# A change to a kernel

A Trainium2 kernel in raw Bass. Each change is traced through the code before it is run; then its result is given, and at the end why.

## The inputs

From the reference program:

~~~python
kernel_name = 'mk_xattn_ffn_d1_seqx_r4_d82c39'
~~~

The reference program's inputs, by name, type and shape:

~~~text
x: float32 [2, 1024, 256]
ctx_1024: float32 [2, 77, 256]
_lenS2: int32 [2]
L0_xattn_Wq: float32 [256, 256]
L0_xattn_Wk: float32 [256, 256]
L0_xattn_Wv: float32 [256, 256]
L0_xattn_Wo: float32 [256, 256]
L0_ffn_centroids: float32 [16, 256]
L0_ffn_expert_biases: float32 [16]
L0_ffn_Wr: float32 [16, 256, 256]
L0_ffn_br: float32 [16, 256]
L0_ffn_Ws: float32 [2, 256, 256]
L0_ffn_bs: float32 [2, 256]
~~~

## The kernel

This version passes the check below. Parts that the changes do not touch are left out, as marked.

~~~python
import numpy as np
from contextlib import ExitStack
import concourse.bass as bass
from concourse import mybir
BATCH, SEQ, D, HEADS, NKEYS = 2, 1024, 256, 16, 77
DH = D // HEADS
EXPERTS, SHARED, TOPK = 16, 2, 2
P = 128
TOKENS = BATCH * SEQ
TILES = TOKENS // P
DC = D // P
GROUP = 32
BANKS = P // GROUP
PAIRKEYS = 2 * NKEYS
ROWS = HEADS * NKEYS
FRONT = P // 2
REST = NKEYS - FRONT
PAIRS, OCTS = HEADS // 2, 2
RESTROWS = HEADS // OCTS * REST
CH = PAIRS + OCTS
GROUPS = [(0, 4), (4, 8), (8, CH)]
EPS = 1e-5
REGION = TOKENS + P
DUMMY = EXPERTS * REGION
ROW = D + 1
YROWS = TOPK * TOKENS
PADROW = YROWS
LISTS = 4 * -(-(YROWS // P + EXPERTS - 1) // 4)
WHOLE = 2.0 ** 23
HANDOVER = 10
_COLS, _n = {}, 0
for _name, _w in (("ident", P), ("before", P), ("headmask", 2), ("key", NKEYS),
                  ("frontkey", 1), ("fronthead", 2), ("restkey", 1), ("resthead", HEADS // OCTS), ("expert", EXPERTS), ("region", EXPERTS),
                  ("upto", EXPERTS * EXPERTS), ("list", 1), ("listrow", 1), ("ids", TILES * TOPK)):
    _COLS[_name] = (_n, _n + _w)
    _n += _w
NCONST = _n
def _constants():
    c = np.zeros((P, NCONST), np.float32)
    p = np.arange(P)
    def put(name, a):
        c[:, slice(*_COLS[name])] = a
    put("ident", np.eye(P))
    put("before", p[:, None] < p[None, :])
    put("headmask", (p[:, None] // DH % 2 == np.arange(2)[None, :]) / np.sqrt(DH))
    put("key", np.arange(NKEYS)[None, :])
    put("frontkey", (p % FRONT)[:, None])
    put("fronthead", p[:, None] // FRONT == np.arange(2)[None, :])
    put("restkey", (FRONT + p % REST)[:, None])
    put("resthead", p[:, None] // REST == np.arange(HEADS // OCTS)[None, :])
    put("expert", np.arange(EXPERTS)[None, :])
    put("region", np.arange(EXPERTS)[None, :] * REGION)
    e = np.arange(EXPERTS)
    put("upto", (e[None, :] <= e[:, None]).reshape(1, -1))
    put("list", p[:, None])
    put("listrow", p[:, None] * P)
    put("ids", (p[:, None, None] + P * np.arange(TILES)[None, :, None]
                + TOKENS * np.arange(TOPK)[None, None, :]).reshape(P, -1))
    return c
def build(nc, x_in, ctxT_in, lens_in, wq_in, wk_in, wv_in, wo_in, centT_in, ebias_in, wrT_in, br_in,
          wsT_in, bs_in, const_in, out):
    f32, bf16, i32, u32 = mybir.dt.float32, mybir.dt.bfloat16, mybir.dt.int32, mybir.dt.uint32
    ALU, ACT, AX = mybir.AluOpType, mybir.ActivationFunctionType, mybir.AxisListType
    ds = bass.ds
    lists = nc.dram_tensor("lists", [DUMMY + P, ROW], f32, kind="Internal").ap()
    y_dram = nc.dram_tensor("y", [YROWS, D], f32, kind="Internal").ap()
    with ExitStack() as ctx:
        def sb(name, shape, dt=f32):
            return ctx.enter_context(nc.sbuf_tensor(name, shape, dt))
        def pb(name, shape):
            return ctx.enter_context(nc.psum_tensor(name, shape, f32))
        def sem(name):
            return ctx.enter_context(nc.semaphore(name))
        const = sb("const", [P, NCONST])
        x = sb("x", [P, TILES, D])
        wq, wk, wv, wo = (sb(n, [P, DC, D]) for n in ("wq", "wk", "wv", "wo"))
        ws = sb("ws", [P, SHARED, DC, D])
        wsr = sb("wsr", [P, DC, D])
        cent = sb("cent", [P, DC, EXPERTS])
        ebias = sb("ebias", [P, EXPERTS])
        bsr = sb("bsr", [P, SHARED, D])
        brow = sb("brow", [P, D])
        wr = sb("wr", [P, DC, EXPERTS * D])
        br = sb("br", [P, EXPERTS * D])
        ctxT = sb("ctxT", [P, DC, BATCH, NKEYS])
        ctxfront = sb("ctxfront", [P, DC, BATCH, P])
        ctxrest = sb("ctxrest", [P, DC, BATCH, RESTROWS])
        lens = sb("lens", [P, BATCH], i32)
        lensf = sb("lensf", [P, BATCH])
        empty = sb("empty", [P, BATCH])
        lenkeep = sb("lenkeep", [P, BATCH])
        valid = sb("valid", [P, BATCH, NKEYS])
        filler = sb("filler", [P, BATCH, NKEYS])
        frontmask = sb("frontmask", [P, BATCH, 2])
        restmask = sb("restmask", [P, BATCH, HEADS // OCTS])
        kT = sb("kT", [P, BATCH, NKEYS])
        kTm = sb("kTm", [P, BATCH, NKEYS])
        kTf = sb("kTf", [P, BATCH, NKEYS])
        kblock = sb("kblock", [P, BATCH, DC, PAIRKEYS])
        vfront = sb("vfront", [P, BATCH, PAIRS, 2, DH])
        vrest = sb("vrest", [P, BATCH, OCTS, HEADS // OCTS, DH])
        onefront = sb("onefront", [P, BATCH, 2, DH])
        onerest = sb("onerest", [P, BATCH, HEADS // OCTS, DH])
# ... lines 104 to 127 left out
        NR = 4
# ... lines 129 to 153 left out
        NL, NY, NU = 16, 8, 4
# ... lines 155 to 160 left out
        S = pb("S", [P, BANKS, 512])
        T = pb("T", [P, 4, P])
        A = pb("A", [P, 4, P])
        B = pb("B", [P, 512])
        O = pb("O", [P, 512])
# ... lines 166 to 169 left out
        sums = [T[:, :, :].rearrange("p a n -> p (a n)"), A[:, :, :].rearrange("p a n -> p (a n)"), B[:, :], O[:, :]]
        def cst(name, parts=P):
            return const[0:parts, slice(*_COLS[name])]
        ident = cst("ident")
        names = ("const", "len", "ctx", "wk", "wv", "wq", "wo", "ws", "bsr", "cent", "ebias", "wr", "br")
        arrived = {n: sem("arrived_" + n) for n in names}
        x_arrived = [sem(f"x_arrived{g}") for g in range(4)]
        pool_set, dve_chain = sem("pool_set"), sem("dve_chain")
        veps_ready, rstd_ready, veps2_ready, rstd2_ready = sem("veps_ready"), sem("rstd_ready"), sem("veps2_ready"), sem("rstd2_ready")
        stats2_ready, shift_ready, shift2_ready = sem("stats2_ready"), sem("shift_ready"), sem("shift2_ready")
        norm2_ready, rank_taken = sem("norm2_ready"), sem("rank_taken")
        id_ready = sem("id_ready")
        rep_ready = sem("rep_ready")
        kproj, kproj_taken, kblock_ready = sem("kproj"), sem("kproj_taken"), sem("kblock_ready")
        vproj, vblock_ready, wsr_ready = sem("vproj"), sem("vblock_ready"), sem("wsr_ready")
        norm_ready, ln1_ready, xn_ready, xT_psum, xT_ready = sem("norm_ready"), sem("ln1_ready"), sem("xn_ready"), sem("xT_psum"), sem("xT_ready")
        q_psum, q_ready = sem("q_psum"), sem("q_ready")
# ... lines 187 to 206 left out
        stored = [sem(f"stored{h}") for h in range(8)]
        def coming(s):
            return s + 2 if 0 <= s and s + 2 < TILES else None
        def is_tile(t):
            return 0 <= t < TILES
        def first_row(engine, k):
            return nc.values_load(start_i[k:k + 1, 0:1], (engine,), min_val=0, max_val=DUMMY,
                                  skip_runtime_bounds_check_because="the table keeps it at most DUMMY")
        def expert_column(engine, k):
            return nc.values_load(expert_i[k:k + 1, 0:1], (engine,), min_val=0, max_val=(EXPERTS - 1) * D,
                                  skip_runtime_bounds_check_because="the table keeps it at most the last expert")
        def list_load(eng, k, row):
            if k >= NL:
                eng.wait_ge(y_sent[(k - NL) % NY], 16 * ((k - NL) // NY + 1))
            eng.dma_start(lrow[:, k % NL, :], lists[ds(row, P), :]).then_inc(l_arrived[k % NL], 16)
        def load_y(eng, g, c):
            eng.dma_start(ysum[:, 4 * g:4 * g + 4, c, :],
                          y_dram[c * TOKENS + g * 4 * P:c * TOKENS + (g + 1) * 4 * P, :]
                          .rearrange("(t p) d -> p t d", p=P)).then_inc(y_back[g], 16)
        def store(eng, h):
            g = h // 2
            eng.wait_ge(sum_ready, 3 * g + (2 if h % 2 == 0 else 3))
            if h % 2 == 1:
                eng.wait_ge(pool_sum_ready, g + 1)
            eng.dma_start(out[h * 2 * P:(h + 1) * 2 * P, :].rearrange("(t p) d -> p t d", p=P),
                          x[:, 2 * h:2 * h + 2, :]).then_inc(stored[h], 16)
        block = ctx.enter_context(nc.Block())
        @block.sync
        def _(sp):
            def load(to, of, name):
                sp.dma_start(to, of).then_inc(arrived[name], 16)
            load(ctxT[:, :, :, :], ctxT_in.rearrange("(c p) b k -> p c b k", p=P), "ctx")
            load(wk[:, :, :], wk_in.rearrange("(c p) n -> p c n", p=P), "wk")
            load(lens[:, :], lens_in.rearrange("(o b) -> o b", o=1).to_broadcast([P, BATCH]), "len")
            load(wv[:, :, :], wv_in.rearrange("(c p) n -> p c n", p=P), "wv")
            load(wq[:, :, :], wq_in.rearrange("(c p) n -> p c n", p=P), "wq")
            load(wo[:, :, :], wo_in.rearrange("(c p) n -> p c n", p=P), "wo")
            for n in range(SHARED):
                sp.dma_start(ws[:, n, :, :], wsT_in[:, n, :].rearrange("(c p) n -> p c n", p=P)).then_inc(arrived["ws"], 16)
            load(bsr[:, :, :], bs_in.rearrange("(o s) n -> o s n", o=1).to_broadcast([P, SHARED, D]), "bsr")
            load(wr[:, :, :], wrT_in.rearrange("(c p) n -> p c n", p=P), "wr")
            load(br[:, :], br_in.rearrange("(o e) n -> o (e n)", o=1).to_broadcast([P, EXPERTS * D]), "br")
            sp.wait_ge(pool_set, 1)
            sp.dma_start(lists[DUMMY:DUMMY + P, :], padblock[:, 0, :]).then_inc(dummy_written, 16)
            per_expert = lists[0:DUMMY, :].rearrange("(e n) w -> e n w", e=EXPERTS)
            for t in range(TILES):
                sp.dma_start(per_expert[:, t * P:(t + 1) * P, :].rearrange("e (a r) w -> e a (r w)", r=RUN),
                             padblock[:, :, :].rearrange("p r w -> p (r w)")).then_inc(filled[t], 16)
            sp.wait_ge(dummy_written, 16)
            sp.wait_ge(table_ready, 1)
            for g in range(0, LISTS, 4):
                four = [first_row(mybir.EngineType.SP, k) for k in range(g, g + 4)]
                if g == 0:
                    for j in range(TOPK * NR):
                        sp.wait_ge(scattered[j], TILES // NR * 16)
                for k in range(g, g + 4):
                    list_load(sp, k, four[k - g])
            for j in range(NY):
                sp.wait_ge(y_sent[j], 16 * (LISTS // NY))
            for g in range(4):
                load_y(sp, g, 0)
            for h in range(1, 8, 2):
                store(sp, h)
            for h in range(8):
                sp.wait_ge(stored[h], 16)
        @block.scalar
        def _(act):
            def load_x(g):
                act.dma_start(x[:, 4 * g:4 * g + 4, :],
                              x_in[g * 4 * P:(g + 1) * 4 * P, :].rearrange("(t p) d -> p t d", p=P)
                              ).then_inc(x_arrived[g], 16)
            act.dma_start(const[:, :], const_in).then_inc(arrived["const"], 16)
            load_x(0)
            act.dma_start(cent[:, :, :],
                          centT_in.rearrange("(c p) e -> p c e", p=P)).then_inc(arrived["cent"], 16)
            act.dma_start(ebias[:, :],
                          ebias_in.rearrange("(o e) -> o e", o=1).to_broadcast([P, EXPERTS])).then_inc(arrived["ebias"], 16)
            for g in range(1, 4):
                load_x(g)
            act.wait_ge(arrived["ctx"], 16)
            keys = ctxT[:, :, :, :].rearrange("p c b k -> p (c b) k")
            nc.scalar.activation(ctxfront[:, :, :, :].rearrange("p c b (s k) -> p (c b) s k", k=FRONT),
                                 keys[:, :, 0:FRONT].unsqueeze(2).to_broadcast([P, DC * BATCH, 2, FRONT]),
                                 ACT.Copy).then_inc(rep_ready, 1)
            nc.scalar.activation(ctxrest[:, :, :, :].rearrange("p c b (h k) -> p (c b) h k", k=REST),
                                 keys[:, :, FRONT:NKEYS].unsqueeze(2).to_broadcast([P, DC * BATCH, HEADS // OCTS, REST]),
                                 ACT.Copy).then_inc(rep_ready, 1)
            def exps(t, g):
                c0, c1 = GROUPS[g]
                act.wait_ge(t_psum, 3 * t + g + 1)
                if g == 0 and t >= 2:
                    act.wait_ge(o_psum, t - 1)
                rows = P if c1 <= PAIRS else RESTROWS
                nc.scalar.activation(pT[t % 2][0:rows, c0:c1, :], T[0:rows, 0:c1 - c0, :], ACT.Exp).then_inc(p_ready, 1)
            def normalise(t):
                act.wait_ge(norm_ready, max(t + 1, 4))
                if t >= 2:
                    act.wait_ge(xT_psum, t - 1)
                nc.scalar.activation(xn[:, t % 2, :], x[:, t, :], ACT.Identity,
                                     bias=shift[:, t:t + 1], scale=rstd[:, t:t + 1]).then_inc(xn_ready, 1)
            def project_queries(t):
                act.wait_ge(xT_psum, t + 1)
                if t >= 2:
                    act.wait_ge(q_psum, t - 1)
                nc.scalar.activation(xnT[:, t % 2, :, :], A[:, DC:2 * DC, :], ACT.Copy).then_inc(xT_ready, 1)
            def take_queries(t):
                act.wait_ge(q_psum, t + 1)
                if t >= 2:
                    act.wait_ge(s_psum, t - 1)
                nc.scalar.activation(qT[:, t % 2, :, :], B[:, D:2 * D].rearrange("p (h n) -> p h n", h=DC),
                                     ACT.Copy).then_inc(q_ready, 1)
            def row(t, c):
                if t >= NR:
                    act.wait_ge(scattered[TOPK * (t % NR) + c], 16 * (t // NR))
                return nc.scalar.activation(urow[t % NR][c][:, 0:D], x[:, t, :], ACT.Identity,
                                            bias=shift2[:, t:t + 1], scale=rstd2[:, t:t + 1])
# ... lines 323 to 383 left out
        def _(pool):
            nc.gpsimd.memset(padblock[:, :, 0:D], 0.0)
            nc.gpsimd.memset(padblock[:, :, D:ROW].bitcast(i32), PADROW).then_inc(pool_set, 1)
            nc.gpsimd.memset(power[:, :], -0.5)
            nc.gpsimd.memset(ones16[:, :], 1.0)
            nc.gpsimd.memset(seen[:, :], 0.0).then_inc(pool_set, 1)
            pool.wait_ge(arrived["const"], 16)
            nc.gpsimd.tensor_copy(before16[:, :], cst("before"))
            nc.gpsimd.tensor_copy(region16[:, :], cst("region", 1))
            nc.gpsimd.tensor_copy(ids[:, :, :].rearrange("p t c -> p (t c)"), cst("ids")).then_inc(pool_set, 1)
            pool.wait_ge(pool_set, 3)
            def scale_x(t, n):
                some, q = slice(t, t + n), t
                pool.wait_ge(ln1_ready, q + n)
                nc.gpsimd.tensor_scalar(veps[:, some], mv[:, some, 1], EPS, None, ALU.add).then_inc(veps_ready, n)
                pool.wait_ge(veps_ready, q + n)
                nc.gpsimd.tensor_tensor(rstd[:, some], veps[:, some], power[:, 0:n], ALU.pow).then_inc(rstd_ready, n)
                pool.wait_ge(rstd_ready, q + n)
                nc.gpsimd.tensor_tensor(shift[:, some], mv[:, some, 0], rstd[:, some], ALU.mult).then_inc(shift_ready, n)
                pool.wait_ge(shift_ready, q + n)
                nc.gpsimd.tensor_scalar(shift[:, some], shift[:, some], -1.0, None, ALU.mult).then_inc(norm_ready, n)
            scale_x(0, 4)
            for s in range(TILES + 3):
                t = s - 1
                if is_tile(t):
                    for c in range(TOPK):
                        if t >= NR:
                            pool.wait_ge(scattered[TOPK * (t % NR) + c], 16 * (t // NR))
                        last = nc.gpsimd.tensor_copy(urow[t % NR][c][:, D:ROW].bitcast(i32), ids[:, t, c:c + 1])
                    last.then_inc(id_ready, 1)
                    pool.wait_ge(ln2_ready, t + 1)
                    one = slice(t, t + 1)
                    nc.gpsimd.tensor_scalar(veps2[:, one], mv2[:, t, 1:2], EPS, None, ALU.add).then_inc(veps2_ready, 1)
                    pool.wait_ge(veps2_ready, t + 1)
                    nc.gpsimd.tensor_tensor(rstd2[:, one], veps2[:, one], power[:, 0:1], ALU.pow).then_inc(rstd2_ready, 1)
                    pool.wait_ge(rstd2_ready, t + 1)
                    nc.gpsimd.tensor_tensor(shift2[:, one], mv2[:, t, 0:1], rstd2[:, one], ALU.mult).then_inc(shift2_ready, 1)
                    pool.wait_ge(shift2_ready, t + 1)
                    nc.gpsimd.tensor_scalar(shift2[:, one], shift2[:, one], -1.0, None, ALU.mult).then_inc(norm2_ready, 1)
                if s + 4 < TILES:
                    scale_x(s + 4, 1)
                t = s - 3
                if is_tile(t):
                    pool.wait_ge(pos_ready, t + 1)
                    pool.wait_ge(id_ready, t + 1)
                    pool.wait_ge(u_ready, t + 1)
                    pool.wait_ge(row1_ready, t + 1)
                    pool.wait_ge(filled[t], 16)
                    for c in range(TOPK):
                        nc.gpsimd.indirect_dma_start(
# ... lines 434 to 451 left out
        def _(dve):
            class Chain:
                base, n = 0, 0
            def link(ins):
                Chain.n += 1
                ins.then_inc(dve_chain, 1)
                dve.wait_ge(dve_chain, Chain.base + Chain.n)
            V = nc.vector
            dve.wait_ge(arrived["const"], 16)
            dve.wait_ge(arrived["len"], 16)
            link(V.tensor_copy(lensf[:, :], lens[:, :]))
            link(V.tensor_scalar(empty[:, :], lensf[:, :], 0.0, None, ALU.is_le))
            link(V.scalar_tensor_tensor(out=lenkeep[:, :], in0=empty[:, :], scalar=float(NKEYS), in1=lensf[:, :],
                                        op0=ALU.mult, op1=ALU.max))
            for b in range(BATCH):
                V.scalar_tensor_tensor(out=frontmask[:, b, :], in0=cst("frontkey").to_broadcast([P, 2]),
                                       scalar=lenkeep[:, b:b + 1], in1=cst("fronthead"), op0=ALU.is_lt, op1=ALU.mult)
                V.scalar_tensor_tensor(out=restmask[:, b, :], in0=cst("restkey").to_broadcast([P, HEADS // OCTS]),
                                       scalar=lenkeep[:, b:b + 1], in1=cst("resthead"), op0=ALU.is_lt, op1=ALU.mult)
                link(V.tensor_scalar(valid[:, b, :], cst("key"), lensf[:, b:b + 1], None, ALU.is_lt))
                link(V.tensor_scalar(filler[:, b, :], valid[:, b, :], -1.0, 1.0, ALU.mult, ALU.add))
                link(V.tensor_scalar(filler[:, b, :], filler[:, b, :], empty[:, b:b + 1], None, ALU.subtract))
            def ln1(t0, n):
                dve.wait_ge(x_arrived[t0 // 4], 16)
                for t in range(t0, t0 + n):
                    last = V.bn_stats(stats[:, t, :], x[:, t, :])
                link(last)
                for t in range(t0, t0 + n):
                    last = V.bn_aggr(mv[:, t, :], stats[:, t, :])
                last.then_inc(ln1_ready, n)
            ln1(0, 4)
            for c in range(DC):
                dve.wait_ge(kproj, DC)
                link(V.tensor_copy(kT[:, :, :], B[:, 256 * c:256 * c + BATCH * NKEYS].rearrange("p (b k) -> p b k", b=BATCH)))
                V.tensor_tensor(kTf[:, :, :], filler[:, :, :], kT[:, :, 0:1].to_broadcast([P, BATCH, NKEYS]), ALU.mult)
                link(V.tensor_tensor(kTm[:, :, :], valid[:, :, :], kT[:, :, :], ALU.mult))
                link(V.tensor_tensor(kTm[:, :, :], kTm[:, :, :], kTf[:, :, :], ALU.add))
                last = V.tensor_tensor(
                    kblock[:, :, c, :].rearrange("p b (h k) -> p b h k", k=NKEYS),
                    kTm[:, :, :].unsqueeze(2).to_broadcast([P, BATCH, 2, NKEYS]),
                    cst("headmask").unsqueeze(1).unsqueeze(3).to_broadcast([P, BATCH, 2, NKEYS]), ALU.mult)
                last.then_inc(kblock_ready, 1)
            for b in range(BATCH):
                V.tensor_copy(onefront[:, b, :, :], frontmask[:, b, :].unsqueeze(2).to_broadcast([P, 2, DH]))
                V.tensor_copy(onerest[0:RESTROWS, b, :, :], restmask[0:RESTROWS, b, :].unsqueeze(2)
                              .to_broadcast([RESTROWS, HEADS // OCTS, DH]))
            for b in range(BATCH):
                dve.wait_ge(vproj, b + 1)
                bank = (T[:, :, :].rearrange("p a n -> p (a n)"), O[:, :])[b]
                V.tensor_tensor(vfront[:, b, :, :, :], bank[:, 0:D].rearrange("p (i s j) -> p i s j", s=2, j=DH),
                                frontmask[:, b, :].unsqueeze(1).unsqueeze(3).to_broadcast([P, PAIRS, 2, DH]), ALU.mult)
                V.tensor_tensor(vrest[0:RESTROWS, b, :, :, :],
                                bank[0:RESTROWS, D:2 * D].rearrange("p (i h j) -> p i h j", i=OCTS, j=DH),
                                restmask[0:RESTROWS, b, :].unsqueeze(1).unsqueeze(3)
                                .to_broadcast([RESTROWS, OCTS, HEADS // OCTS, DH]), ALU.mult).then_inc(vblock_ready, 1)
            dve.wait_ge(arrived["ws"], 16 * SHARED)
            dve.wait_ge(arrived["bsr"], 16)
            link(V.tensor_tensor(wsr[:, :, :], ws[:, 0, :, :], ws[:, 1, :, :], ALU.add))
            link(V.tensor_tensor(brow[:, :], bsr[:, 0, :], bsr[:, 1, :], ALU.add))
            link(V.tensor_scalar(wsr[:, :, :], wsr[:, :, :], 1.0 / SHARED, None, ALU.mult))
            V.tensor_scalar(brow[:, :], brow[:, :], 1.0 / SHARED, None, ALU.mult)
            for c in range(DC):
                last = V.tensor_tensor(wsr[:, c, c * P:(c + 1) * P], wsr[:, c, c * P:(c + 1) * P], ident, ALU.add)
            last.then_inc(wsr_ready, 1)
            def find_max(t):
                dve.wait_ge(s_psum, t + 1)
                sc = S[:, :, 0:2 * PAIRKEYS].rearrange("p i (h k) -> p i h k", k=NKEYS)
                link(V.tensor_reduce(rowmax[:, :].rearrange("p (i h) -> p i h", i=BANKS), sc, AX.X, ALU.max))
            def subtract_max(t):
                if t >= 2:
                    dve.wait_ge(t_psum, 3 * (t - 2) + 3)
                sc = S[:, :, 0:2 * PAIRKEYS].rearrange("p i (h k) -> p i h k", k=NKEYS)
                mx = rowmax[:, :].rearrange("p (i h) -> p i h", i=BANKS).unsqueeze(3)
                for i0, i1, k0, k1, at in ((0, 2, 0, FRONT, 0), (2, 4, 0, FRONT, 4 * P), (0, 4, FRONT, NKEYS, PAIRS * P)):
                    n, w = i1 - i0, k1 - k0
                    V.tensor_tensor(
                        s_sb[t % 2][:, at:at + n * 4 * w].rearrange("p (i h k) -> p i h k", i=n, k=w),
                        sc[:, i0:i1, :, k0:k1], mx[:, i0:i1, :, :].to_broadcast([P, n, 4, w]),
                        ALU.subtract).then_inc(s_ready, 1)
            def take_shared(i):
                dve.wait_ge(ws_psum, 2 * i + 2)
                V.tensor_tensor(x[:, 2 * i:2 * i + 2, :], S[:, i % BANKS, :].rearrange("p (t d) -> p t d", d=D),
                                x[:, 2 * i:2 * i + 2, :], ALU.add).then_inc(ws_taken, 2)
            for s in range(-1, TILES + 3):
                t = s - 1
                if is_tile(t):
                    dve.wait_ge(o_psum, t + 1)
# ... lines 539 to 556 left out
                if is_tile(t):
                    V.tensor_tensor(seen[:, :], seen[:, :], chosen[:, :], ALU.add)
                    dve.wait_ge(rank_taken, t + 1)
                    with nc.allow_low_precision(reason="whole numbers below 2 to the 24, written as int32"):
                        V.tensor_reduce(pos[:, t, :], placed[:, :, :], AX.X, ALU.add).then_inc(pos_ready, 1)
                t = s - 1
                if is_tile(t):
                    dve.wait_ge(out_taken, t + 1)
                    V.bn_stats(stats2[:, :], x[:, t, :]).then_inc(stats2_ready, 1)
                    dve.wait_ge(stats2_ready, t + 1)
                    V.bn_aggr(mv2[:, t, :], stats2[:, :]).then_inc(ln2_ready, 1)
                if s >= 0 and s + 4 < TILES:
                    ln1(s + 4, 1)
                t = s - 2
                if is_tile(t):
                    dve.wait_ge(r_psum, t + 1)
                    V.tensor_tensor(logits[:, t, :], O[:, 0:EXPERTS], ebias[:, :], ALU.add).then_inc(r_taken, 1)
                if is_tile(s + 1):
                    subtract_max(s + 1)
                if is_tile(t):
# ... lines 577 to 579 left out
                    link(V.tensor_tensor(onehot[:, :, :], cst("expert").unsqueeze(1).to_broadcast([P, TOPK, EXPERTS]),
                                         idx8[:, 0:TOPK].unsqueeze(2).to_broadcast([P, TOPK, EXPERTS]), ALU.is_equal))
                    V.tensor_tensor(chosen[:, :], onehot[:, 0, :], onehot[:, 1, :], ALU.add).then_inc(chosen_ready, 1)
                if s == TILES + 1:
                    take_shared(0)
            dve.wait_ge(count_psum, 1)
            link(V.tensor_scalar(tiled[:, :], B[0:LISTS, 0:EXPERTS], (P - 1) / 2, 1.0 / P, ALU.add, ALU.mult))
# ... lines 587 to 621 left out
            for g in range(4):
# ... lines 623 to 629 left out
                for i in range(3):
                    t = 4 * g + i
                    dve.wait_ge(part_ready, 3 * g + i + 1)
                    V.scalar_tensor_tensor(out=x[:, t, :], in0=ysum[:, t, 1, :],
                                           scalar=gate[:, 1, t:t + 1], in1=part[:, i, :],
                                           op0=ALU.mult, op1=ALU.add).then_inc(sum_ready, 1)
        @block.tensor
        def _(pe):
            M = nc.tensor.matmul
            def transpose(o, i):
                return M(o, i, ident, start=True, stop=True, is_transpose=True)
            pe.wait_ge(arrived["ctx"], 16)
            pe.wait_ge(arrived["wk"], 16)
            for h in range(DC):
                for c in range(DC):
                    last = M(B[:, 256 * h:256 * h + BATCH * NKEYS], wk[:, c, h * P:(h + 1) * P],
                             ctxT[:, c, :, :].rearrange("p b k -> p (b k)"), start=(c == 0), stop=(c == DC - 1))
                last.then_inc(kproj, 1)
            pe.wait_ge(arrived["wv"], 16)
            pe.wait_ge(rep_ready, 2)
            pe.wait_ge(arrived["const"], 16)
            pe.wait_ge(pool_set, 3)
            for b in range(BATCH):
                bank = (T[:, :, :].rearrange("p a n -> p (a n)"), O[:, :])[b]
                for c in range(DC):
                    M(bank[:, 0:D], ctxfront[:, c, b, :], wv[:, c, :],
                      start=(c == 0), stop=(c == DC - 1))
                for c in range(DC):
                    last = M(bank[0:RESTROWS, D:2 * D], ctxrest[:, c, b, :], wv[:, c, :], start=(c == 0), stop=(c == DC - 1))
                last.then_inc(vproj, 1)
            def transpose_x(t):
                pe.wait_ge(xn_ready, t + 1)
                for c in range(DC):
                    last = transpose(A[:, DC + c, :], xn[:, t % 2, c * P:(c + 1) * P])
                last.then_inc(xT_psum, 1)
            def queries(t):
                pe.wait_ge(xT_ready, t + 1)
                for h in range(DC):
                    for c in range(DC):
                        last = M(B[:, D + h * P:D + (h + 1) * P], wq[:, c, h * P:(h + 1) * P],
                                 xnT[:, t % 2, c, :], start=(c == 0), stop=(c == DC - 1))
                last.then_inc(q_psum, 1)
            def scores(t):
                pe.wait_ge(q_ready, t + 1)
                if t >= 1:
                    pe.wait_ge(s_ready, 3 * t)
                for h in range(DC):
                    for i in range(BANKS):
                        rows = slice(i * GROUP, (i + 1) * GROUP)
                        last = M(S[:, i, h * PAIRKEYS:(h + 1) * PAIRKEYS], qT[rows, t % 2, h, :],
                                 kblock[rows, t // (TILES // BATCH), h, :], start=True, stop=True)
                last.then_inc(s_psum, 1)
            def transpose_scores(t, g):
                c0, c1 = GROUPS[g]
                pe.wait_ge(s_ready, 3 * t + g + 1)
                if t > 0 or g > 0:
                    pe.wait_ge(p_ready, 3 * t + g)
                for c in range(c0, c1):
                    rows = P if c < PAIRS else RESTROWS
                    at = c * P if c < PAIRS else PAIRS * P + (c - PAIRS) * RESTROWS
                    last = transpose(T[0:rows, c - c0, :], s_sb[t % 2][:, at:at + rows])
                last.then_inc(t_psum, 1)
# ... lines 692 to 710 left out
            def shared(t):
                if t >= 2 * BANKS:
                    pe.wait_ge(ws_taken, t - t % 2 - 2 * BANKS + 2)
                pe.wait_ge(uT_ready, t + 1)
                for c in range(DC):
                    last = M(S[:, t // 2 % BANKS, t % 2 * D:(t % 2 + 1) * D], uT[t][:, c, :], wsr[:, c, :], start=(c == 0), stop=(c == DC - 1))
                last.then_inc(ws_psum, 1)
            pe.wait_ge(arrived["wq"], 16)
            transpose_x(0)
            pe.wait_ge(kblock_ready, DC)
            queries(0)
            pe.wait_ge(xT_ready, 1)
            transpose_x(1)
            pe.wait_ge(q_ready, 1)
            queries(1)
            scores(0)
            pe.wait_ge(vblock_ready, BATCH)
            pe.wait_ge(arrived["wo"], 16)
            pe.wait_ge(arrived["cent"], 16)
            pe.wait_ge(pool_set, 3)
            for s in range(TILES + 3):
                n = coming(s)
# ... lines 733 to 767 left out
                if n is not None:
                    if is_tile(s - 2):
                        pe.wait_ge(uT_ready, s - 1)
                    pe.wait_ge(xT_ready, n)
                    transpose_x(n)
                t = s - 2
                if is_tile(t):
                    pe.wait_ge(uT_ready, t + 1)
# ... lines 776 to 804 left out
            AHEAD = 2
            def list_transposes(k):
                pe.wait_ge(l_arrived[k % NL], 16 * (k // NL) + 16)
                if k < 4:
                    pe.wait_ge(ws_taken, 4 + 2 * k)
                for c in range(DC):
                    last = transpose(flips[k % 4][:, c * P:(c + 1) * P], lrow[:, k % NL, c * P:(c + 1) * P])
                last.then_inc(lT_psum, 1)
# ... lines 813 to 829 left out
_OUTS = [((TOKENS, D), "float32")]
def kernel(x, ctx_1024, _lenS2, L0_xattn_Wq, L0_xattn_Wk, L0_xattn_Wv, L0_xattn_Wo, L0_ffn_centroids,
# ... lines 832 to 835 left out
    def banked(w):
        return a(w).reshape(D, BANKS, DC, GROUP).transpose(0, 2, 1, 3).reshape(D, D)
# ... lines 838 to 852 left out
    for name, v in laid.items():
        v = np.ascontiguousarray(v)
        arrays[f"in_{name}"] = v
        args.append(nc.dram_tensor(f"in_{name}", v.shape, mybir.dt.from_np(v.dtype), kind="ExternalInput").ap())
    for i, (shape, dt) in enumerate(_OUTS):
        args.append(nc.dram_tensor(f"out_{i}", shape, mybir.dt.from_np(np.dtype(dt)), kind="ExternalOutput").ap())
# ... lines 859 to 862 left out
~~~

## The check

Each version is built for the chip and then run in the instruction-level simulator with its race detector on. The run must end, and the outputs must be finite and agree with the reference within bounds. A version can fail by a data race, a semaphore race, a deadlock, NaN or inf, wrong values, a read of memory that it has not written, or a refusal by the build. The simulator fills memory that was never written with NaN and refuses most reads of bytes that still belong to an earlier tile.

## Change 1, to the kernel above

~~~diff
--- before.py
+++ after.py
@@ -29,12 +29,12 @@
 WHOLE = 2.0 ** 23
 HANDOVER = 10
 _COLS, _n = {}, 0
-for _name, _w in (("ident", P), ("before", P), ("headmask", 2), ("key", NKEYS),
-                  ("frontkey", 1), ("fronthead", 2), ("restkey", 1), ("resthead", HEADS // OCTS), ("expert", EXPERTS), ("region", EXPERTS),
+for _name, _w in (("ident", P), ("headmask", 2), ("key", NKEYS), ("frontkey", 1), ("fronthead", 2), ("restkey", 1),
+                  ("resthead", HEADS // OCTS), ("before", P), ("expert", EXPERTS), ("region", EXPERTS),
                   ("upto", EXPERTS * EXPERTS), ("list", 1), ("listrow", 1), ("ids", TILES * TOPK)):
     _COLS[_name] = (_n, _n + _w)
     _n += _w
-NCONST = _n
+NCONST, NFIRST = _n, _COLS["before"][0]
 def _constants():
     c = np.zeros((P, NCONST), np.float32)
     p = np.arange(P)
@@ -91,11 +91,11 @@
         lenkeep = sb("lenkeep", [P, BATCH])
         valid = sb("valid", [P, BATCH, NKEYS])
         filler = sb("filler", [P, BATCH, NKEYS])
+        ctxfill = sb("ctxfill", [P, DC, BATCH])
+        ctxkept = sb("ctxkept", [P, DC, BATCH, NKEYS])
+        ctxkeys = sb("ctxkeys", [P, DC, BATCH, NKEYS])
         frontmask = sb("frontmask", [P, BATCH, 2])
         restmask = sb("restmask", [P, BATCH, HEADS // OCTS])
-        kT = sb("kT", [P, BATCH, NKEYS])
-        kTm = sb("kTm", [P, BATCH, NKEYS])
-        kTf = sb("kTf", [P, BATCH, NKEYS])
         kblock = sb("kblock", [P, BATCH, DC, PAIRKEYS])
         vfront = sb("vfront", [P, BATCH, PAIRS, 2, DH])
         vrest = sb("vrest", [P, BATCH, OCTS, HEADS // OCTS, DH])
@@ -171,16 +171,17 @@
         def cst(name, parts=P):
             return const[0:parts, slice(*_COLS[name])]
         ident = cst("ident")
-        names = ("const", "len", "ctx", "wk", "wv", "wq", "wo", "ws", "bsr", "cent", "ebias", "wr", "br")
+        names = ("const", "rest", "len", "ctx", "wk", "wv", "wq", "wo", "ws", "bsr", "cent", "ebias", "wr", "br")
         arrived = {n: sem("arrived_" + n) for n in names}
-        x_arrived = [sem(f"x_arrived{g}") for g in range(4)]
+        XGROUPS = [(0, 2), (2, 4), (4, 8), (8, 12), (12, 16)]
+        x_arrived = [sem(f"x_arrived{g}") for g in range(len(XGROUPS))]
         pool_set, dve_chain = sem("pool_set"), sem("dve_chain")
         veps_ready, rstd_ready, veps2_ready, rstd2_ready = sem("veps_ready"), sem("rstd_ready"), sem("veps2_ready"), sem("rstd2_ready")
         stats2_ready, shift_ready, shift2_ready = sem("stats2_ready"), sem("shift_ready"), sem("shift2_ready")
         norm2_ready, rank_taken = sem("norm2_ready"), sem("rank_taken")
         id_ready = sem("id_ready")
         rep_ready = sem("rep_ready")
-        kproj, kproj_taken, kblock_ready = sem("kproj"), sem("kproj_taken"), sem("kblock_ready")
+        ctx_kept, kproj, kblock_ready = sem("ctx_kept"), sem("kproj"), sem("kblock_ready")
         vproj, vblock_ready, wsr_ready = sem("vproj"), sem("vblock_ready"), sem("wsr_ready")
         norm_ready, ln1_ready, xn_ready, xT_psum, xT_ready = sem("norm_ready"), sem("ln1_ready"), sem("xn_ready"), sem("xT_psum"), sem("xT_ready")
         q_psum, q_ready = sem("q_psum"), sem("q_ready")
@@ -207,6 +208,9 @@
         stored = [sem(f"stored{h}") for h in range(8)]
         def coming(s):
             return s + 2 if 0 <= s and s + 2 < TILES else None
+        def load_x(eng, g):
+            t0, t1 = XGROUPS[g]
+            eng.dma_start(x[:, t0:t1, :], x_in[t0 * P:t1 * P, :].rearrange("(t p) d -> p t d", p=P)).then_inc(x_arrived[g], 16)
         def is_tile(t):
             return 0 <= t < TILES
         def first_row(engine, k):
@@ -235,12 +239,16 @@
         def _(sp):
             def load(to, of, name):
                 sp.dma_start(to, of).then_inc(arrived[name], 16)
+            load(lens[:, :], lens_in.rearrange("(o b) -> o b", o=1).to_broadcast([P, BATCH]), "len")
             load(ctxT[:, :, :, :], ctxT_in.rearrange("(c p) b k -> p c b k", p=P), "ctx")
             load(wk[:, :, :], wk_in.rearrange("(c p) n -> p c n", p=P), "wk")
-            load(lens[:, :], lens_in.rearrange("(o b) -> o b", o=1).to_broadcast([P, BATCH]), "len")
+            load(wq[:, :, :], wq_in.rearrange("(c p) n -> p c n", p=P), "wq")
             load(wv[:, :, :], wv_in.rearrange("(c p) n -> p c n", p=P), "wv")
-            load(wq[:, :, :], wq_in.rearrange("(c p) n -> p c n", p=P), "wq")
             load(wo[:, :, :], wo_in.rearrange("(c p) n -> p c n", p=P), "wo")
+            load(cent[:, :, :], centT_in.rearrange("(c p) e -> p c e", p=P), "cent")
+            load(ebias[:, :], ebias_in.rearrange("(o e) -> o e", o=1).to_broadcast([P, EXPERTS]), "ebias")
+            load_x(sp, 3)
+            load_x(sp, 4)
             for n in range(SHARED):
                 sp.dma_start(ws[:, n, :, :], wsT_in[:, n, :].rearrange("(c p) n -> p c n", p=P)).then_inc(arrived["ws"], 16)
             load(bsr[:, :, :], bs_in.rearrange("(o s) n -> o s n", o=1).to_broadcast([P, SHARED, D]), "bsr")
@@ -271,18 +279,11 @@
                 sp.wait_ge(stored[h], 16)
         @block.scalar
         def _(act):
-            def load_x(g):
-                act.dma_start(x[:, 4 * g:4 * g + 4, :],
-                              x_in[g * 4 * P:(g + 1) * 4 * P, :].rearrange("(t p) d -> p t d", p=P)
-                              ).then_inc(x_arrived[g], 16)
-            act.dma_start(const[:, :], const_in).then_inc(arrived["const"], 16)
-            load_x(0)
-            act.dma_start(cent[:, :, :],
-                          centT_in.rearrange("(c p) e -> p c e", p=P)).then_inc(arrived["cent"], 16)
-            act.dma_start(ebias[:, :],
-                          ebias_in.rearrange("(o e) -> o e", o=1).to_broadcast([P, EXPERTS])).then_inc(arrived["ebias"], 16)
-            for g in range(1, 4):
-                load_x(g)
+            load_x(act, 0)
+            act.dma_start(const[:, 0:NFIRST], const_in[:, 0:NFIRST]).then_inc(arrived["const"], 16)
+            load_x(act, 1)
+            act.dma_start(const[:, NFIRST:NCONST], const_in[:, NFIRST:NCONST]).then_inc(arrived["rest"], 16)
+            load_x(act, 2)
             act.wait_ge(arrived["ctx"], 16)
             keys = ctxT[:, :, :, :].rearrange("p c b k -> p (c b) k")
             nc.scalar.activation(ctxfront[:, :, :, :].rearrange("p c b (s k) -> p (c b) s k", k=FRONT),
@@ -299,7 +300,7 @@
                 rows = P if c1 <= PAIRS else RESTROWS
                 nc.scalar.activation(pT[t % 2][0:rows, c0:c1, :], T[0:rows, 0:c1 - c0, :], ACT.Exp).then_inc(p_ready, 1)
             def normalise(t):
-                act.wait_ge(norm_ready, max(t + 1, 4))
+                act.wait_ge(norm_ready, t - t % 2 + 2 if t < 4 else t - t % 4 + 4)
                 if t >= 2:
                     act.wait_ge(xT_psum, t - 1)
                 nc.scalar.activation(xn[:, t % 2, :], x[:, t, :], ACT.Identity,
@@ -387,7 +388,7 @@
             nc.gpsimd.memset(power[:, :], -0.5)
             nc.gpsimd.memset(ones16[:, :], 1.0)
             nc.gpsimd.memset(seen[:, :], 0.0).then_inc(pool_set, 1)
-            pool.wait_ge(arrived["const"], 16)
+            pool.wait_ge(arrived["rest"], 16)
             nc.gpsimd.tensor_copy(before16[:, :], cst("before"))
             nc.gpsimd.tensor_copy(region16[:, :], cst("region", 1))
             nc.gpsimd.tensor_copy(ids[:, :, :].rearrange("p t c -> p (t c)"), cst("ids")).then_inc(pool_set, 1)
@@ -402,7 +403,8 @@
                 nc.gpsimd.tensor_tensor(shift[:, some], mv[:, some, 0], rstd[:, some], ALU.mult).then_inc(shift_ready, n)
                 pool.wait_ge(shift_ready, q + n)
                 nc.gpsimd.tensor_scalar(shift[:, some], shift[:, some], -1.0, None, ALU.mult).then_inc(norm_ready, n)
-            scale_x(0, 4)
+            scale_x(0, 2)
+            scale_x(2, 2)
             for s in range(TILES + 3):
                 t = s - 1
                 if is_tile(t):
@@ -420,8 +422,8 @@
                     nc.gpsimd.tensor_tensor(shift2[:, one], mv2[:, t, 0:1], rstd2[:, one], ALU.mult).then_inc(shift2_ready, 1)
                     pool.wait_ge(shift2_ready, t + 1)
                     nc.gpsimd.tensor_scalar(shift2[:, one], shift2[:, one], -1.0, None, ALU.mult).then_inc(norm2_ready, 1)
-                if s + 4 < TILES:
-                    scale_x(s + 4, 1)
+                if s < 3:
+                    scale_x(4 * s + 4, 4)
                 t = s - 3
                 if is_tile(t):
                     pool.wait_ge(pos_ready, t + 1)
@@ -460,59 +462,69 @@
             dve.wait_ge(arrived["const"], 16)
             dve.wait_ge(arrived["len"], 16)
             link(V.tensor_copy(lensf[:, :], lens[:, :]))
-            link(V.tensor_scalar(empty[:, :], lensf[:, :], 0.0, None, ALU.is_le))
-            link(V.scalar_tensor_tensor(out=lenkeep[:, :], in0=empty[:, :], scalar=float(NKEYS), in1=lensf[:, :],
-                                        op0=ALU.mult, op1=ALU.max))
-            for b in range(BATCH):
-                V.scalar_tensor_tensor(out=frontmask[:, b, :], in0=cst("frontkey").to_broadcast([P, 2]),
-                                       scalar=lenkeep[:, b:b + 1], in1=cst("fronthead"), op0=ALU.is_lt, op1=ALU.mult)
-                V.scalar_tensor_tensor(out=restmask[:, b, :], in0=cst("restkey").to_broadcast([P, HEADS // OCTS]),
-                                       scalar=lenkeep[:, b:b + 1], in1=cst("resthead"), op0=ALU.is_lt, op1=ALU.mult)
-                link(V.tensor_scalar(valid[:, b, :], cst("key"), lensf[:, b:b + 1], None, ALU.is_lt))
-                link(V.tensor_scalar(filler[:, b, :], valid[:, b, :], -1.0, 1.0, ALU.mult, ALU.add))
-                link(V.tensor_scalar(filler[:, b, :], filler[:, b, :], empty[:, b:b + 1], None, ALU.subtract))
+            V.tensor_scalar(empty[:, :], lensf[:, :], 0.0, None, ALU.is_le)
+            keys = [P, BATCH, NKEYS]
+            V.tensor_tensor(valid[:, :, :], cst("key").unsqueeze(1).to_broadcast(keys),
+                            lensf[:, :].unsqueeze(2).to_broadcast(keys), ALU.is_lt)
+            link(V.tensor_tensor(filler[:, :, :], cst("key").unsqueeze(1).to_broadcast(keys),
+                                 lensf[:, :].unsqueeze(2).to_broadcast(keys), ALU.is_ge))
             def ln1(t0, n):
-                dve.wait_ge(x_arrived[t0 // 4], 16)
+                dve.wait_ge(x_arrived[[g for g, (a, _) in enumerate(XGROUPS) if a <= t0][-1]], 16)
                 for t in range(t0, t0 + n):
                     last = V.bn_stats(stats[:, t, :], x[:, t, :])
                 link(last)
                 for t in range(t0, t0 + n):
                     last = V.bn_aggr(mv[:, t, :], stats[:, t, :])
                 last.then_inc(ln1_ready, n)
-            ln1(0, 4)
+            ln1(0, 2)
+            dve.wait_ge(arrived["ctx"], 16)
+            four = [P, DC, BATCH, NKEYS]
+            link(V.scalar_tensor_tensor(out=ctxfill[:, :, :], in0=empty[:, :].unsqueeze(1).to_broadcast([P, DC, BATCH]), scalar=0.0,
+                                        in1=ctxT[:, :, :, 0], op0=ALU.is_equal, op1=ALU.mult))
+            V.tensor_tensor(ctxkept[:, :, :, :], valid[:, :, :].unsqueeze(1).to_broadcast(four), ctxT[:, :, :, :], ALU.mult)
+            link(V.tensor_tensor(ctxkeys[:, :, :, :], filler[:, :, :].unsqueeze(1).to_broadcast(four),
+                                 ctxfill[:, :, :].unsqueeze(3).to_broadcast(four), ALU.mult))
+            V.tensor_tensor(ctxkeys[:, :, :, :], ctxkeys[:, :, :, :], ctxkept[:, :, :, :], ALU.add).then_inc(ctx_kept, 1)
+            link(V.scalar_tensor_tensor(out=lenkeep[:, :], in0=empty[:, :], scalar=float(NKEYS), in1=lensf[:, :],
+                                        op0=ALU.mult, op1=ALU.max))
+            for b in range(BATCH):
+                V.scalar_tensor_tensor(out=frontmask[:, b, :], in0=cst("frontkey").to_broadcast([P, 2]),
+                                       scalar=lenkeep[:, b:b + 1], in1=cst("fronthead"), op0=ALU.is_lt, op1=ALU.mult)
+                last = V.scalar_tensor_tensor(out=restmask[:, b, :], in0=cst("restkey").to_broadcast([P, HEADS // OCTS]),
+                                              scalar=lenkeep[:, b:b + 1], in1=cst("resthead"), op0=ALU.is_lt, op1=ALU.mult)
+            link(last)
             for c in range(DC):
-                dve.wait_ge(kproj, DC)
-                link(V.tensor_copy(kT[:, :, :], B[:, 256 * c:256 * c + BATCH * NKEYS].rearrange("p (b k) -> p b k", b=BATCH)))
-                V.tensor_tensor(kTf[:, :, :], filler[:, :, :], kT[:, :, 0:1].to_broadcast([P, BATCH, NKEYS]), ALU.mult)
-                link(V.tensor_tensor(kTm[:, :, :], valid[:, :, :], kT[:, :, :], ALU.mult))
-                link(V.tensor_tensor(kTm[:, :, :], kTm[:, :, :], kTf[:, :, :], ALU.add))
-                last = V.tensor_tensor(
+                dve.wait_ge(kproj, c + 1)
+                V.tensor_tensor(
                     kblock[:, :, c, :].rearrange("p b (h k) -> p b h k", k=NKEYS),
-                    kTm[:, :, :].unsqueeze(2).to_broadcast([P, BATCH, 2, NKEYS]),
-                    cst("headmask").unsqueeze(1).unsqueeze(3).to_broadcast([P, BATCH, 2, NKEYS]), ALU.mult)
-                last.then_inc(kblock_ready, 1)
-            for b in range(BATCH):
-                V.tensor_copy(onefront[:, b, :, :], frontmask[:, b, :].unsqueeze(2).to_broadcast([P, 2, DH]))
-                V.tensor_copy(onerest[0:RESTROWS, b, :, :], restmask[0:RESTROWS, b, :].unsqueeze(2)
-                              .to_broadcast([RESTROWS, HEADS // OCTS, DH]))
-            for b in range(BATCH):
-                dve.wait_ge(vproj, b + 1)
-                bank = (T[:, :, :].rearrange("p a n -> p (a n)"), O[:, :])[b]
-                V.tensor_tensor(vfront[:, b, :, :, :], bank[:, 0:D].rearrange("p (i s j) -> p i s j", s=2, j=DH),
-                                frontmask[:, b, :].unsqueeze(1).unsqueeze(3).to_broadcast([P, PAIRS, 2, DH]), ALU.mult)
-                V.tensor_tensor(vrest[0:RESTROWS, b, :, :, :],
-                                bank[0:RESTROWS, D:2 * D].rearrange("p (i h j) -> p i h j", i=OCTS, j=DH),
-                                restmask[0:RESTROWS, b, :].unsqueeze(1).unsqueeze(3)
-                                .to_broadcast([RESTROWS, OCTS, HEADS // OCTS, DH]), ALU.mult).then_inc(vblock_ready, 1)
-            dve.wait_ge(arrived["ws"], 16 * SHARED)
-            dve.wait_ge(arrived["bsr"], 16)
-            link(V.tensor_tensor(wsr[:, :, :], ws[:, 0, :, :], ws[:, 1, :, :], ALU.add))
-            link(V.tensor_tensor(brow[:, :], bsr[:, 0, :], bsr[:, 1, :], ALU.add))
-            link(V.tensor_scalar(wsr[:, :, :], wsr[:, :, :], 1.0 / SHARED, None, ALU.mult))
-            V.tensor_scalar(brow[:, :], brow[:, :], 1.0 / SHARED, None, ALU.mult)
-            for c in range(DC):
-                last = V.tensor_tensor(wsr[:, c, c * P:(c + 1) * P], wsr[:, c, c * P:(c + 1) * P], ident, ALU.add)
-            last.then_inc(wsr_ready, 1)
+                    B[:, 256 * c:256 * c + BATCH * NKEYS].rearrange("p (b k) -> p b k", b=BATCH)
+                    .unsqueeze(2).to_broadcast([P, BATCH, 2, NKEYS]),
+                    cst("headmask").unsqueeze(1).unsqueeze(3).to_broadcast([P, BATCH, 2, NKEYS]), ALU.mult).then_inc(kblock_ready, 1)
+            ln1(2, 2)
+            def value_blocks():
+                for b in range(BATCH):
+                    V.tensor_copy(onefront[:, b, :, :], frontmask[:, b, :].unsqueeze(2).to_broadcast([P, 2, DH]))
+                    V.tensor_copy(onerest[0:RESTROWS, b, :, :], restmask[0:RESTROWS, b, :].unsqueeze(2)
+                                  .to_broadcast([RESTROWS, HEADS // OCTS, DH]))
+                for b in range(BATCH):
+                    dve.wait_ge(vproj, b + 1)
+                    bank = (O[:, :], A[:, :, :].rearrange("p a n -> p (a n)"))[b]
+                    V.tensor_tensor(vfront[:, b, :, :, :], bank[:, 0:D].rearrange("p (i s j) -> p i s j", s=2, j=DH),
+                                    frontmask[:, b, :].unsqueeze(1).unsqueeze(3).to_broadcast([P, PAIRS, 2, DH]), ALU.mult)
+                    V.tensor_tensor(vrest[0:RESTROWS, b, :, :, :],
+                                    bank[0:RESTROWS, D:2 * D].rearrange("p (i h j) -> p i h j", i=OCTS, j=DH),
+                                    restmask[0:RESTROWS, b, :].unsqueeze(1).unsqueeze(3)
+                                    .to_broadcast([RESTROWS, OCTS, HEADS // OCTS, DH]), ALU.mult).then_inc(vblock_ready, 1)
+            def shared_weights():
+                dve.wait_ge(arrived["ws"], 16 * SHARED)
+                dve.wait_ge(arrived["bsr"], 16)
+                link(V.tensor_tensor(wsr[:, :, :], ws[:, 0, :, :], ws[:, 1, :, :], ALU.add))
+                link(V.tensor_tensor(brow[:, :], bsr[:, 0, :], bsr[:, 1, :], ALU.add))
+                link(V.tensor_scalar(wsr[:, :, :], wsr[:, :, :], 1.0 / SHARED, None, ALU.mult))
+                V.tensor_scalar(brow[:, :], brow[:, :], 1.0 / SHARED, None, ALU.mult)
+                for c in range(DC):
+                    last = V.tensor_tensor(wsr[:, c, c * P:(c + 1) * P], wsr[:, c, c * P:(c + 1) * P], ident, ALU.add)
+                last.then_inc(wsr_ready, 1)
             def find_max(t):
                 dve.wait_ge(s_psum, t + 1)
                 sc = S[:, :, 0:2 * PAIRKEYS].rearrange("p i (h k) -> p i h k", k=NKEYS)
@@ -532,6 +544,8 @@
                 dve.wait_ge(ws_psum, 2 * i + 2)
                 V.tensor_tensor(x[:, 2 * i:2 * i + 2, :], S[:, i % BANKS, :].rearrange("p (t d) -> p t d", d=D),
                                 x[:, 2 * i:2 * i + 2, :], ALU.add).then_inc(ws_taken, 2)
+            dve.wait_ge(arrived["rest"], 16)
+            dve.wait_ge(arrived["ebias"], 16)
             for s in range(-1, TILES + 3):
                 t = s - 1
                 if is_tile(t):
@@ -565,8 +579,6 @@
                     V.bn_stats(stats2[:, :], x[:, t, :]).then_inc(stats2_ready, 1)
                     dve.wait_ge(stats2_ready, t + 1)
                     V.bn_aggr(mv2[:, t, :], stats2[:, :]).then_inc(ln2_ready, 1)
-                if s >= 0 and s + 4 < TILES:
-                    ln1(s + 4, 1)
                 t = s - 2
                 if is_tile(t):
                     dve.wait_ge(r_psum, t + 1)
@@ -580,6 +592,12 @@
                     link(V.tensor_tensor(onehot[:, :, :], cst("expert").unsqueeze(1).to_broadcast([P, TOPK, EXPERTS]),
                                          idx8[:, 0:TOPK].unsqueeze(2).to_broadcast([P, TOPK, EXPERTS]), ALU.is_equal))
                     V.tensor_tensor(chosen[:, :], onehot[:, 0, :], onehot[:, 1, :], ALU.add).then_inc(chosen_ready, 1)
+                if s == -1:
+                    value_blocks()
+                if s == 0:
+                    shared_weights()
+                if 0 <= s < 3:
+                    ln1(4 * s + 4, 4)
                 if s == TILES + 1:
                     take_shared(0)
             dve.wait_ge(count_psum, 1)
@@ -638,19 +656,15 @@
             M = nc.tensor.matmul
             def transpose(o, i):
                 return M(o, i, ident, start=True, stop=True, is_transpose=True)
-            pe.wait_ge(arrived["ctx"], 16)
+            pe.wait_ge(ctx_kept, 1)
             pe.wait_ge(arrived["wk"], 16)
             for h in range(DC):
                 for c in range(DC):
                     last = M(B[:, 256 * h:256 * h + BATCH * NKEYS], wk[:, c, h * P:(h + 1) * P],
-                             ctxT[:, c, :, :].rearrange("p b k -> p (b k)"), start=(c == 0), stop=(c == DC - 1))
+                             ctxkeys[:, c, :, :].rearrange("p b k -> p (b k)"), start=(c == 0), stop=(c == DC - 1))
                 last.then_inc(kproj, 1)
-            pe.wait_ge(arrived["wv"], 16)
-            pe.wait_ge(rep_ready, 2)
-            pe.wait_ge(arrived["const"], 16)
-            pe.wait_ge(pool_set, 3)
-            for b in range(BATCH):
-                bank = (T[:, :, :].rearrange("p a n -> p (a n)"), O[:, :])[b]
+            def project_values(b):
+                bank = (O[:, :], A[:, :, :].rearrange("p a n -> p (a n)"))[b]
                 for c in range(DC):
                     M(bank[:, 0:D], ctxfront[:, c, b, :], wv[:, c, :],
                       start=(c == 0), stop=(c == DC - 1))
@@ -715,16 +729,20 @@
                 for c in range(DC):
                     last = M(S[:, t // 2 % BANKS, t % 2 * D:(t % 2 + 1) * D], uT[t][:, c, :], wsr[:, c, :], start=(c == 0), stop=(c == DC - 1))
                 last.then_inc(ws_psum, 1)
+            pe.wait_ge(arrived["const"], 16)
+            transpose_x(0)
             pe.wait_ge(arrived["wq"], 16)
-            transpose_x(0)
             pe.wait_ge(kblock_ready, DC)
             queries(0)
             pe.wait_ge(xT_ready, 1)
             transpose_x(1)
-            pe.wait_ge(q_ready, 1)
+            scores(0)
+            pe.wait_ge(arrived["wv"], 16)
+            pe.wait_ge(rep_ready, 2)
+            project_values(0)
             queries(1)
-            scores(0)
-            pe.wait_ge(vblock_ready, BATCH)
+            pe.wait_ge(xT_ready, 2)
+            project_values(1)
             pe.wait_ge(arrived["wo"], 16)
             pe.wait_ge(arrived["cent"], 16)
             pe.wait_ge(pool_set, 3)
@@ -769,6 +787,7 @@
                     if is_tile(s - 2):
                         pe.wait_ge(uT_ready, s - 1)
                     pe.wait_ge(xT_ready, n)
+                    pe.wait_ge(vblock_ready, BATCH)
                     transpose_x(n)
                 t = s - 2
                 if is_tile(t):
~~~

### Trace

1. The hunks in order.
- Constants: columns reordered, `before` moved behind `resthead`, `NFIRST` added.
- SBUF: `ctxfill`, `ctxkept`, `ctxkeys` come; `kT`, `kTm`, `kTf` go.
- Semaphores: `arrived["rest"]`, five `x_arrived`, `ctx_kept`; `kproj_taken` goes.
- A shared `load_x` with `XGROUPS`; SP loads reordered and given `cent`, `ebias`, x groups 3 and 4; ACT loads x groups 0 to 2 and `const` in two parts.
- `normalise`: a new `norm_ready` threshold.
- Pool: waits on `rest`; `scale_x` in groups 2, 2, 4, 4, 4.
- DVE: masks rebuilt, context masked before the key projection, `kblock` read straight from bank B with `kproj` at `c + 1`; value blocks and shared weights moved into the loop; values come from banks O and A; `ln1` regrouped; waits on `rest` and `ebias`.
- PE: waits `ctx_kept`, projects `ctxkeys`; values split into two calls; the `vblock_ready` wait moved before `transpose_x(n)`.

2. Constants. The first part holds ident, headmask, key, frontkey, fronthead, restkey, resthead. The early DVE code reads key, frontkey, fronthead, restkey, resthead, headmask, all below `NFIRST`, after `arrived["const"]`. `cst("expert")` is read in the loop, after `dve.wait_ge(arrived["rest"], 16)`. Pool copies before, region and ids after `pool.wait_ge(arrived["rest"], 16)`. PE needs ident, and waits for `const` before `transpose_x(0)`. Each part has its own semaphore with one DMA, so 16 means that part has landed.

3. x groups. `ln1(0, 2)` picks index 0, `ln1(2, 2)` index 1, `ln1(4, 4)` index 2, `ln1(8, 4)` index 3, `ln1(12, 4)` index 4. Each index covers exactly its tiles. `ln1_ready` climbs 2, 4, 8, 12, 16.

4. Do the Pool counts match? `scale_x(0, 2)` waits 2, `scale_x(2, 2)` waits 4; s=0 gives `scale_x(4, 4)` waiting 8, s=1 waits 12, s=2 waits 16. `power[:, 0:n]` never exceeds the former width 4. `normalise(0)` waits for 2, `normalise(2)` for 4, `normalise(4)` for 8, `normalise(15)` for 16. All are reached.

5. Can the later `ln1` close a cycle? DVE at s=0 does `subtract_max(1)`, which needs scores of tile 1, hence `q_ready` 2 and tiles 0 and 1 normalised, `norm_ready` 2. `ln1(4, 4)` follows. Pool at s=1 finishes `norm2_ready` for tile 0 before waiting `ln1_ready` 12; DVE at s=1 needs `subtract_max(2)`, hence tile 2, `norm_ready` 4. PE transposes tile 4 at s=2, after `norm_ready` 8 is reachable. The ACT loop is left out, but the printed dependencies show no cycle.

6. Is the masked context equal to the masked keys? With 0 < len < 77, `filler` is key ≥ len and `ctxfill` is context row 0, so padded keys project to key 0, as before. With len ≤ 0, `valid` is 0 and `empty == 0` is false, so all keys are 0; the old filler was 1 − 0 − 1 = 0. The projection is linear, so values agree.

7. Are the same-engine reads held? The Trainium skill's Vector engine page says that the drain does not make a same-engine read after write safe. `empty` and `valid` precede the linked `filler` on one queue; `ctxfill` is linked; `ctxkept` precedes the linked product into `ctxkeys`; `lenkeep` and the last mask are linked. PE's first read of `ctxkeys` follows `pe.wait_ge(ctx_kept, 1)`. Each has a wait behind its producer.

8. The kblock operands: one tensor input from PSUM (B), one from SBUF, output in SBUF with three free dims of 2, 2, 77. This is legal for VectorE.

9. When does DVE read B? PE runs, for h = 0 and 1:
`last = M(B[:, 256 * h:256 * h + BATCH * NKEYS], ...)` twice, then `last.then_inc(kproj, 1)`.
For h=0 the columns are 0 to 153; `kproj` becomes 1. PE goes on without a wait to h=1, columns 256 to 409. DVE for c=0 does `dve.wait_ge(kproj, c + 1)`, that is 1, and reads `B[:, 0:154]` on all 128 partitions. The columns are disjoint, but `B = pb("B", [P, 512])` is 512 fp32 = 2048 bytes per partition, one whole bank.

10. Does anything else order that read against the h=1 matmuls? `kblock_ready` is waited on by PE only at `pe.wait_ge(kblock_ready, DC)`, after both halves. DVE's chain waits concern its own work. PE's waits on `ctx_kept` and `wk` both precede h=0. So the c=0 read and the h=1 writes are unordered, in all four quadrants of one bank. The PSUM page of the Trainium skill says that a TensorE write and a VectorE read in the same bank and quadrant collide even at disjoint columns, and that guarding must go by bank and quadrant. The removed line `dve.wait_ge(kproj, DC)` held exactly this pair apart. For c=1 the wait is 2 and all PE writes are done; only the c=0 trip is exposed.

11. Could time hide it? DVE has lenkeep and mask work after `ctx_kept`, but PE also waits for `wk`, and if that DMA is later DVE is already waiting at `kproj` 1 and starts as h=1 runs. No semaphore excludes the overlap.

12. The other PSUM moves. `queries(0)` writes B 256 to 511 after `kblock_ready` 2. `queries(1)` follows `scores(0)`, which waited `q_ready` 1, so ACT's read of B is over. `project_values(0)` writes O, free at that time. `project_values(1)` writes A after `pe.wait_ge(xT_ready, 2)`, so ACT's read of A is over. `transpose_x(2)` writes A after `vblock_ready` 2.

13. Between the prologue and that last wait stand left-out PE lines at s=0. Whether they read `vfront` or write A or O is not printed; DVE waits for `o_psum` 1 only at s=1. This stays open and is not counted.

14. Does DVE reach `value_blocks`? At s=-1 it follows `subtract_max(0)`, which needs `scores(0)`, issued before the value projections. `vproj` 1 and 2 then come, and `scores(1)` can use `s_ready` 3. No hang here.

15. Weighing. The counts, masks and moved loads hold. The finding is step 10: bank B is read by VectorE for c=0 while TensorE may write its second half, at the start of the kernel, before any other doubt. The forecast is a data race by PSUM bank conflict; what remains for a pass is a detector that compares bytes only or timing that keeps the two apart.

Verdict before the run: it fails with a data race (chance of passing: 12 in 100).

### Result

The version failed with a data race.

~~~text
PsumBankConflict: PSUM bank conflict (core 0): DVE READ(B) and the earlier PE WRITE(B) both use PSUM bank 6, partitions 0-31, and nothing orders them: the earlier instruction is PE instruction #4 and engine DVE is only synchronized with PE instructions through #2.
Prior Instruction I-3048 :  PE Matmult out=[dt.float32@B_set+256:[[512, 128], [1, 154]]] in=[dt.float32@ctxkeys_set+154:[[308, 128], [1, 154]], dt.float32@wk_set+384:[[512, 128], [1, 128]]] start_tensor_calc=False stop_tensor_calc=True tile_size=(128, 128) tile_position=(0, 0)  update:S[kproj]++1
Current Instruction I-1822 : DVE TensorTensor wait:S[kproj]>=1 out=[dt.float32@kblock_set:[[616, 128], [308, 2], [1, 154]]] in=[dt.float32@B_set:[[512, 128], [77, 2], [0, 2], [1, 77]], dt.float32@const_set+128:[[669, 128], [0, 2], [1, 2], [0, 77]]] op=AluOpType.mult  update:S[kblock_ready]++1
~~~

## Trying a fix

Step 10 found it: PE instruction #4 writes `B_set+256` for h=1, while the DVE read of `B_set` waits only for `kproj>=1`, hence order through #2. Both use bank 6. The repair tried here waits for both halves, so `kproj` has to reach `DC`.

~~~diff
--- before.py
+++ after.py
@@ -495,5 +495,5 @@
             link(last)
             for c in range(DC):
-                dve.wait_ge(kproj, c + 1)
+                dve.wait_ge(kproj, DC)
                 V.tensor_tensor(
                     kblock[:, :, c, :].rearrange("p b (h k) -> p b h k", k=NKEYS),
~~~

At `kproj` 2 all four key matmuls are complete, and the next writer of B, `queries(0)`, waits for `kblock_ready` 2. The wait adds no cycle, because the h=1 matmuls need nothing further from DVE. The value banks O and A are each read only after their own `vproj` count. The remaining risk is the moved `vblock_ready` wait, which now follows left-out PE lines at s=0 that may touch `vfront`, A or O. Chance of passing: 85 in 100.

The patched version passed the check.

The pass confirms that waiting for both halves removes the bank conflict and that this run showed no other fault; the patched version was not run on a chip. It cures the fault with order that the shared bank requires. It gives up the overlap of the first `kblock` multiply with the h=1 matmuls and keeps the rest of the change. The forecast's remark on left-out lines at s=0 names a risk; the cause does not rest on it.

## Why change 1 failed

The rule is that of the PSUM page of the Trainium skill: guard PSUM by bank and quadrant, not by address. The passing kernel kept it here with `dve.wait_ge(kproj, DC)`.

A chip would be harmed too whenever the accesses overlap: by that page such a pair raises `PSUM_COLLISION`, and the reader mostly gets wrong data. Not run on a chip.

The trace in hindsight. The forecast of a data race was right, and for the right cause; steps 9 and 10 decided it, and both hold. The result settles the doubt in step 15 about "a detector that compares bytes only": it compares banks. Step 13 rested on left-out lines at s=0; the patched version leaves that order unchanged, and its pass shows no fault there in the simulator.

To carry over. When one wait for a whole producer loop is split into a wait per trip, check whether the later trips write a PSUM bank and quadrant that an earlier trip's consumer on another engine reads or writes; disjoint columns do not separate two engines there.
